# A change to a kernel

A Trainium2 kernel in Tile for eight cores. Each change is traced through the code before it is run; then its result is given, and at the end why.

## The kernel

This version passes the check below. Lines that stand in the diff are not repeated here, as marked.

~~~python
import numpy as np
import ml_dtypes
import concourse.bass as bass
import concourse.tile as tile
from concourse import mybir
F32 = mybir.dt.float32
BF16 = mybir.dt.bfloat16
OP = mybir.AluOpType
AF = mybir.ActivationFunctionType
AX = mybir.AxisListType.X
EPS = 1e-5
# ... lines 12 to 18 stand in the diff
    keep = np.arange(P)[None, :] >= m
    mask = keep.astype(np.float32)
# ... lines 21 to 80 stand in the diff
            if l == 0:
                for t in range(4):
                    nc.sync.dma_start(
# ... lines 84 to 105 stand in the diff
        )
        wq_v = wqkv[:, 0:128].rearrange("p (g j d) -> p g j d", g=4, j=4)
        pq_v = pcw[:, 0:128].rearrange("p (g j d) -> p g j d", g=4, j=4)
        wqz_v = wqz[:].rearrange("p v (g j d) -> p v g j d", g=4, j=4)
        for j in range(4):
            nc.vector.scalar_tensor_tensor(
# ... lines 112 to 122 stand in the diff
            for t in range(n):
                nc.vector.bn_stats(st[:, t, :], src(t))
                nc.vector.bn_aggr(mv[:, t, :], st[:, t, :])
            return mv
        def rstd_of(mv, n, tagp):
            ve = sp.tile([P, n], F32, name="ve", tag="ve" + tagp)
            rstd = sp.tile([P, n], F32, name="rstd", tag="rs" + tagp)
# ... lines 130 to 159 stand in the diff
                        start=True, stop=True,
                    )
                dst = qz[:, :, 2 * jj : 2 * jj + 2, :].rearrange("p t j n -> p j t n")
                if jj == 0:
# ... lines 164 to 174 stand in the diff
                else:
                    nc.tensor.matmul(pv[:, 128:256], xT[:, t, :], wkv[:, 128:256], start=True, stop=True)
                nc.scalar.activation(
# ... lines 178 to 447 stand in the diff
~~~

## The check

Each version is built for the chip and then run in the instruction-level simulator with its race detector on. The run must end, and the outputs must be finite and agree with the reference within bounds. A version can fail by a data race, a semaphore race, a deadlock, NaN or inf, wrong values, a read of memory that it has not written, or a refusal by the build. The simulator fills memory that was never written with NaN and refuses most reads of bytes that still belong to an earlier tile. Tile gives a tile its slot at its first write; tiles of one tag take their slots in the order in which the code first writes them, while other ready work may be reordered; a deadlock over slots is found when the kernel is built. The race detector takes semaphore waits and drains, with what follows from them, as order. Queue order serves between TensorE's matmuls and transposes, except in the row-tile case below; on another engine it does not order a compute instruction's write after an earlier compute instruction's read, whatever the distance. It also counts as data races, when nothing orders them, two engines on one PSUM bank and 32-partition quadrant, reads included; two matmuls from different row tiles of one tiling mode into one bank and quadrant; and two Pool instructions in which different Q7 cores both read or both write the same 16 partitions, the cores being counted from each operand's start partition. A wait on an engine's compute instruction covers its earlier compute instructions. Most reads of SBUF or PSUM bytes last written under another tensor's name are refused, padding included.

## Change 1, to the kernel above

~~~diff
--- before.py
+++ after.py
@@ -12,7 +12,14 @@
 L, E, H, F = 4, 4, 128, 512
 P = 128
 def input_shard_spec():
-    return {"L0_attn_x": (("core_a", "core_b", "hbm"), None, None)}
+    c8 = ("core_a", "core_b", "hbm")
+    return {
+        "L0_attn_x": (c8, None, None),
+        "L0_ffn_w1": (("core_a", "core_b"), "hbm", None, None),
+        "L0_ffn_b1": (("core_a", "core_b"), "hbm", None),
+        "L0_ffn_ln_g": (("core_a", "core_b"), "hbm", None),
+        "L0_ffn_ln_b": (("core_a", "core_b"), "hbm", None),
+    }
 def _consts():
     ident = np.eye(P, dtype=np.float32)
     m = np.arange(P)[:, None]
@@ -21,60 +28,74 @@
     neg = np.where(keep, 0.0, -1e38).astype(np.float32)
     bd = (np.arange(16)[None, :] == (m // 8)).astype(np.float32)
     bd = np.repeat(bd, 9, axis=1)
-    cat = np.concatenate([ident, mask, neg, bd], axis=1)
+    cat = np.concatenate([mask, neg, bd], axis=1)
     thr = np.zeros((P, 16), np.float32)
     for e in range(4):
         for f in range(4):
             thr[:, e * 4 + f] = -1e-37 if f < e else 0.0
-    return cat.astype(ml_dtypes.bfloat16), thr
+    return ident.astype(ml_dtypes.bfloat16), cat.astype(ml_dtypes.bfloat16), thr
 def kernel(tc, ins, outs):
     nc = tc.nc
     x_in = ins["L0_attn_x"]
     out = outs[0]
-    cat_np, thr_np = _consts()
+    id_np, cat_np, thr_np = _consts()
     NC_ = cat_np.shape[1]
     with (
         tc.sbuf_pool(name="const", bufs=1) as cp,
         tc.sbuf_pool(name="work", bufs=2) as wp,
-        tc.sbuf_pool(name="small", bufs=4) as sp,
-        tc.psum_pool(name="ps", bufs=2) as pp,
+        tc.sbuf_pool(name="small", bufs=6) as sp,
+        tc.psum_pool(name="psb", bufs=2) as ppb,
+        tc.psum_pool(name="psm", bufs=4) as ppm,
     ):
+        def big(shape, name):
+            return ppb.tile(shape, F32, name=name, tag="big")
+        def one(shape, name, dt=F32):
+            return ppm.tile(shape, dt, name=name, tag="m")
         xnat = cp.tile([P, 8, H], BF16, name="xnat")
         xv = x_in.rearrange("b (t p) h -> p (b t) h", p=P)
-        xres = [cp.tile([P, 4, H], BF16, name=f"xres{a}") for a in range(2)]
-        xrv = x_in.rearrange("b n h -> (b n) h").rearrange("(a p s) h -> a p s h", a=2, s=4)
+        xres = cp.tile([P, 4, 2, H], BF16, name="xres")
+        ident = cp.tile([P, P], BF16, name="ident")
         cat = cp.tile([P, NC_], BF16, name="cat")
         wqkv = cp.tile([P, 3 * H], BF16, name="wqkv")
         wo = cp.tile([P, H], BF16, name="wo")
         thr = cp.tile([P, 16], F32, name="thr")
         rw = cp.tile([P, L, E], BF16, name="rw")
         rb = cp.tile([P, L * E], BF16, name="rb")
-        gb = cp.tile([32, H], BF16, name="gb")
-        b1s = cp.tile([P, F], BF16, name="b1s")
+        gb = cp.tile([4, H], BF16, name="gb")
+        b1bc = cp.tile([P, 2, F], BF16, name="b1bc")
         b2p = cp.tile([P, L, 4, H], BF16, name="b2p")
-        w1r = [cp.tile([P, E, F], BF16, name=f"w1r{l}") for l in range(L)]
+        w1r = cp.tile([P, 2, F], BF16, name="w1r")
         w2 = [cp.tile([P, E, 4, H], BF16, name=f"w2_{l}") for l in range(L)]
+        nc.scalar.dma_start(ident[:], nc.inline_tensor(id_np, name="id_c")[:, :])
         nc.sync.dma_start(xnat[:, 0:4, :], xv[:, 0:4, :])
         nc.scalar.dma_start(wqkv[:], ins["L0_attn_wqkv"][:, :])
-        nc.scalar.dma_start(cat[:], nc.inline_tensor(cat_np, name="cat_c")[:, :])
+        nc.sync.dma_start(cat[:], nc.inline_tensor(cat_np, name="cat_c")[:, :])
         nc.sync.dma_start(xnat[:, 4:8, :], xv[:, 4:8, :])
-        nc.gpsimd.memset(b1s[:], 0.0)
-        nc.vector.memset(b2p[:], 0.0)
-        nc.gpsimd.dma_start(gb[0:16, :], ins["L0_ffn_ln_g"].rearrange("l e h -> (l e) h"))
-        nc.gpsimd.dma_start(gb[16:32, :], ins["L0_ffn_ln_b"].rearrange("l e h -> (l e) h"))
-        nc.gpsimd.dma_start(b1s[0:16, :], ins["L0_ffn_b1"].rearrange("l e f -> (l e) f"))
-        nc.sync.dma_start(xres[0][:], xrv[0])
-        nc.sync.dma_start(w1r[0][:], ins["L0_ffn_w1"][0].rearrange("e h f -> h e f"))
-        nc.scalar.dma_start(wo[:], ins["L0_attn_wo"][:, :])
-        nc.gpsimd.dma_start(rw[:], ins["L0_ffn_router_w"].rearrange("l h e -> h l e"))
+        nc.sync.dma_start(gb[0:2, :], ins["L0_ffn_ln_g"].rearrange("l e h -> (l e) h"))
+        nc.sync.dma_start(gb[2:4, :], ins["L0_ffn_ln_b"].rearrange("l e h -> (l e) h"))
+        nc.sync.dma_start(w1r[:], ins["L0_ffn_w1"].rearrange("l e h f -> h (l e) f"))
+        nc.gpsimd.dma_start(
+            b1bc[:].rearrange("p a f -> p (a f)"),
+            ins["L0_ffn_b1"].rearrange("l e f -> (l e f)").partition_broadcast(P),
+        )
+        nc.sync.dma_start(wo[:], ins["L0_attn_wo"][:, :])
+        nc.sync.dma_start(xres[:], x_in.rearrange("b (p s) h -> p b s h", s=2))
+        nc.sync.dma_start(thr[:], nc.inline_tensor(thr_np, name="thr_c")[:, :])
+        nc.sync.dma_start(rw[:], ins["L0_ffn_router_w"].rearrange("l h e -> h l e"))
         nc.gpsimd.dma_start(
             rb[:], ins["L0_ffn_router_b"].rearrange("l e -> (l e)").partition_broadcast(P)
         )
-        nc.gpsimd.dma_start(thr[:], nc.inline_tensor(thr_np, name="thr_c")[:, :])
-        nc.sync.dma_start(xres[1][:], xrv[1])
+        ones = cp.tile([P, P], BF16, name="ones")
+        nc.vector.memset(ones[:], 1.0)
+        mhalf = cp.tile([P, 8], F32, name="mhalf")
+        nc.vector.memset(mhalf[:], -0.5)
+        wqz = cp.tile([P, 4, P], BF16, name="wqz")
+        nc.gpsimd.memset(wqz[:], 0.0)
+        nc.gpsimd.memset(b2p[:], 0.0)
+        cmbp = [cp.tile([P, P], BF16, name=f"cmbp{a}") for a in range(3)]
+        for a in range(3):
+            nc.gpsimd.memset(cmbp[a][:], 0.0)
         for l in range(L):
-            if l > 0:
-                nc.sync.dma_start(w1r[l][:], ins["L0_ffn_w1"][l].rearrange("e h f -> h e f"))
             nc.sync.dma_start(
                 w2[l][:], ins["L0_ffn_w2"][l].rearrange("e (p c) h -> p e c h", c=4)
             )
@@ -84,22 +105,11 @@
                         b2p[4 * t : 4 * t + 4, :, t, :],
                         ins["L0_ffn_b2"].rearrange("l e h -> e l h"),
                     )
-        ident = cat[:, 0:128]
-        cmask = cat[:, 128:256]
-        nmask = cat[:, 256:384]
-        bdm = cat[:, 384:528]
-        ones = cp.tile([P, P], BF16, name="ones")
-        nc.gpsimd.memset(ones[:], 1.0)
-        mhalf = cp.tile([P, 8], F32, name="mhalf")
-        nc.gpsimd.memset(mhalf[:], -0.5)
-        wqz = cp.tile([P, 4, P], BF16, name="wqz")
-        nc.gpsimd.memset(wqz[:], 0.0)
-        cmbp = [cp.tile([P, P], BF16, name=f"cmbp{a}") for a in range(2)]
-        for a in range(2):
-            nc.gpsimd.memset(cmbp[a][:], 0.0)
-        nc.gpsimd.tensor_scalar(b1s[0:16, :], b1s[0:16, :], 1.0 / 128.0, 0.0, OP.mult, OP.add)
+        cmask = cat[:, 0:128]
+        nmask = cat[:, 128:256]
+        bdm = cat[:, 256:400]
         wkv = cp.tile([P, 256], BF16, name="wkv")
-        pcw = pp.tile([P, 384], F32, name="pcw", tag="y")
+        pcw = one([P, 384], "pcw")
         nc.tensor.matmul(pcw[:], ones[:], wqkv[:], start=True, stop=True)
         nc.vector.scalar_tensor_tensor(
             wkv[:], pcw[:, 128:384], -1.0 / 128.0, wqkv[:, 128:384], OP.mult, OP.add
@@ -112,11 +122,6 @@
                 wqz_v[:, j, :, j, :], pq_v[:, :, j, :], -1.0 / 128.0, wq_v[:, :, j, :],
                 OP.mult, OP.add,
             )
-        woc = cp.tile([P, H], BF16, name="woc")
-        wos = cp.tile([P, 1], F32, name="wos")
-        nc.vector.tensor_reduce(wos[:], wo[:], AX, OP.add)
-        nc.vector.tensor_scalar(wos[:], wos[:], -1.0 / 128.0, None, OP.mult)
-        nc.vector.tensor_scalar(woc[:], wo[:], wos[:], None, OP.add)
         def bn(src, n, tagp):
             st = sp.tile([P, n, 6], F32, name="st", tag="st" + tagp)
             mv = sp.tile([P, n, 2], F32, name="mv", tag="mv" + tagp)
@@ -130,30 +135,34 @@
             nc.gpsimd.tensor_scalar(ve[:], mv[:, :, 1], 1.0, EPS, OP.mult, OP.add)
             nc.gpsimd.tensor_tensor(rstd[:], ve[:], mhalf[:, 0:n], OP.pow)
             return ve, rstd
-        x1 = [cp.tile([P, 4, H], F32, name=f"x1_{a}") for a in range(2)]
-        X = [cp.tile([P, 4, H], F32, name=f"X{a}") for a in range(2)]
-        first = {}
-        def attn(a):
-            hs = slice(4 * a, 4 * a + 4)
+        x1 = cp.tile([P, 8, H], F32, name="x1")
+        X = cp.tile([P, 8, H], F32, name="X")
+        f_mup = cp.tile([P, 8], F32, name="f_mup")
+        f_r = cp.tile([P, 8], F32, name="f_r")
+        f_std = cp.tile([P, 8], F32, name="f_std")
+        f_nstd = cp.tile([P, 8], F32, name="f_nstd")
+        woc = cp.tile([P, H], BF16, name="woc")
+        def prep_wo():
+            wos = cp.tile([P, 1], F32, name="wos")
+            nc.vector.tensor_reduce(wos[:], wo[:], AX, OP.add)
+            nc.vector.tensor_scalar(wos[:], wos[:], -1.0 / 128.0, None, OP.mult)
+            nc.vector.tensor_scalar(woc[:], wo[:], wos[:], None, OP.add)
+        def prep(a):
             xT = wp.tile([P, 4, P], BF16, name="xT")
-            tp = pp.tile([P, 4, P], BF16, name="tp", tag="misc")
+            tp = one([P, 4, P], "tp", BF16)
             for t in range(4):
-                nc.tensor.transpose(tp[:, t, :], xnat[:, 4 * a + t, :], ident)
+                nc.tensor.transpose(tp[:, t, :], xnat[:, 4 * a + t, :], ident[:])
             nc.scalar.activation(xT[:], tp[:], AF.Copy)
             mv = bn(lambda t: xnat[:, 4 * a + t, :], 4, "a")
             ve, r = rstd_of(mv, 4, "a")
-            r2 = sp.tile([P, 4], F32, name="r2")
-            nc.vector.reciprocal(r2[:], ve[:])
-            se = sp.tile([P, 4], F32, name="se")
-            nc.vector.scalar_tensor_tensor(se[:], ve[:], EPS, r[:], OP.mult, OP.mult)
             xs = xT[:].rearrange("p t n -> p (t n)")
             kT = wp.tile([P, 4, P], BF16, name="kT")
             qz = wp.tile([P, 4, 4, P], BF16, name="qz")
-            pk = pp.tile([P, 4, P], F32, name="pk", tag="misc")
+            pk = one([P, 4, P], "pk")
             nc.tensor.matmul(pk[:].rearrange("p t n -> p (t n)"), wkv[:, 0:128], xs, start=True, stop=True)
             nc.scalar.activation(kT[:], pk[:], AF.Relu)
             for jj in range(2):
-                pq = pp.tile([P, 2, 4, P], F32, name="pq", tag="big")
+                pq = big([P, 2, 4, P], "pq")
                 for j2 in range(2):
                     nc.tensor.matmul(
                         pq[:, j2].rearrange("p t n -> p (t n)"), wqz[:, 2 * jj + j2, :], xs,
@@ -164,11 +173,15 @@
                     nc.scalar.activation(dst, pq[:], AF.Relu)
                 else:
                     nc.vector.tensor_scalar(dst, pq[:], 0.0, None, OP.max)
+            r2 = sp.tile([P, 4], F32, name="r2")
+            nc.vector.reciprocal(r2[:], ve[:])
+            se = sp.tile([P, 4], F32, name="se")
+            nc.vector.scalar_tensor_tensor(se[:], ve[:], EPS, r[:], OP.mult, OP.mult)
             v1 = wp.tile([P, 4, 16, 9], BF16, name="v1")
             ktok = wp.tile([P, 2, P], BF16, name="ktok")
             nc.gpsimd.tensor_copy(v1[:, :, :, 8], r[:].unsqueeze(2).to_broadcast([P, 4, 16]))
             for t in range(4):
-                pv = pp.tile([P, 256], F32, name="pv", tag="y")
+                pv = one([P, 256], "pv")
                 if t % 2 == 0:
                     nc.tensor.matmul(pv[:], xT[:, t, :], wkv[:], start=True, stop=True)
                     nc.scalar.activation(ktok[:, t // 2, :], pv[:, 0:128], AF.Relu)
@@ -178,270 +191,294 @@
                     v1[:, t, :, 0:8], pv[:, 128:256].rearrange("p (h d) -> p h d", d=8),
                     AF.Copy, scale=r2[:, t : t + 1],
                 )
-            kv = wp.tile([P, 2, 144], BF16, name="kv")
-            pkv = pp.tile([P, 2, 144], F32, name="pkv", tag="y")
-            for b in range(2):
-                nc.tensor.matmul(
-                    pkv[:, b, :], ktok[:, b, :], v1[:, 2 * b].rearrange("p h e -> p (h e)"),
-                    start=True, stop=True,
-                )
-            nc.vector.tensor_tensor(kv[:], pkv[:], bdm.unsqueeze(1).to_broadcast([P, 2, 144]), OP.mult)
-            yT_ps = pp.tile([P, 4, P], BF16, name="yTp", tag="misc")
-            yn = wp.tile([P, 4, H], BF16, name="yn")
-            for b in range(2):
-                py = pp.tile([P, 2, 16, 9], F32, name="py", tag="y")
-                for i in range(2):
-                    t = 2 * b + i
-                    sT = wp.tile([P, 4, 4, P], BF16, name="sT")
-                    psd = pp.tile([P, 2, 512], F32, name="psd", tag="big")
-                    psa = pp.tile([P, 2, 512], F32, name="psa", tag="big")
-                    for g in range(2, 4):
+            return kT, qz, v1, ktok, se
+        def batch(a, b, pr):
+            kT, qz, v1, ktok, se = pr
+            kv = wp.tile([P, 144], BF16, name="kv")
+            py = None
+            yn = wp.tile([P, 2, H], BF16, name="yn")
+            for i in range(2):
+                t = 2 * b + i
+                sT = wp.tile([P, 4, 4, P], BF16, name="sT", bufs=3)
+                psa = big([P, 2, 512], "psa")
+                psd = big([P, 2, 512], "psd")
+                for g in range(2, 4):
+                    nc.tensor.matmul(
+                        psa[:, g - 2, :].rearrange("p (j n) -> p j n", n=P), ident[:],
+                        nmask.unsqueeze(1).to_broadcast([P, 4, P]),
+                        start=True, stop=False, skip_group_check=True,
+                    )
+                for g in range(4):
+                    ps = psd if g < 2 else psa
+                    nc.tensor.matmul(
+                        ps[:, g % 2, :], kT[32 * g : 32 * g + 32, t, :],
+                        qz[32 * g : 32 * g + 32, t].rearrange("p j n -> p (j n)"),
+                        start=(g < 2), stop=True, tile_position=(32 * g, 0),
+                        skip_group_check=True,
+                    )
+                nc.vector.tensor_tensor(
+                    sT[:, 0:2].rearrange("p g j n -> p (g j) n"),
+                    psd[:].rearrange("p g (j n) -> p (g j) n", n=P),
+                    cmask.unsqueeze(1).to_broadcast([P, 8, P]),
+                    OP.mult,
+                )
+                nc.scalar.activation(
+                    sT[:, 2:4].rearrange("p g j n -> p g (j n)"), psa[:], AF.Relu
+                )
+                if i == 0:
+                    pkv = one([P, 144], "pkv")
+                    nc.tensor.matmul(
+                        pkv[:], ktok[:, b, :], v1[:, 2 * b].rearrange("p h e -> p (h e)"),
+                        start=True, stop=True,
+                    )
+                    nc.vector.tensor_tensor(kv[:], pkv[:], bdm, OP.mult)
+                    py = one([P, 2, 16, 9], "py")
+                if i == 1:
+                    for j in range(4):
                         nc.tensor.matmul(
-                            psa[:, g - 2, :].rearrange("p (j n) -> p j n", n=P), ident,
-                            nmask.unsqueeze(1).to_broadcast([P, 4, P]),
-                            start=True, stop=False, skip_group_check=True,
+                            py[:, i].rearrange("p h e -> p (h e)"), qz[:, t, j, :], kv[:],
+                            start=(j == 0), stop=False, skip_group_check=True,
                         )
-                    for g in range(4):
-                        ps = psd if g < 2 else psa
-                        nc.tensor.matmul(
-                            ps[:, g % 2, :], kT[32 * g : 32 * g + 32, t, :],
-                            qz[32 * g : 32 * g + 32, t].rearrange("p j n -> p (j n)"),
-                            start=(g < 2), stop=True, tile_position=(32 * g, 0),
-                            skip_group_check=True,
-                        )
-                    nc.vector.tensor_tensor(
-                        sT[:, 0:2].rearrange("p g j n -> p (g j) n"),
-                        psd[:].rearrange("p g (j n) -> p (g j) n", n=P),
-                        cmask.unsqueeze(1).to_broadcast([P, 8, P]),
-                        OP.mult,
-                    )
-                    nc.scalar.activation(
-                        sT[:, 2:4].rearrange("p g j n -> p g (j n)"), psa[:], AF.Relu
-                    )
-                    if i == 1:
-                        for j in range(4):
-                            nc.tensor.matmul(
-                                py[:, i].rearrange("p h e -> p (h e)"), qz[:, t, j, :], kv[:, b, :],
-                                start=(j == 0), stop=False, skip_group_check=True,
-                            )
-                    for hh in range(16):
-                        nc.tensor.matmul(
-                            py[:, i, hh, :], sT[:, hh // 4, hh % 4, :], v1[:, t, hh, :],
-                            start=(i == 0), stop=True, skip_group_check=True,
-                        )
-                den = sp.tile([P, 2, 16], F32, name="den")
-                nc.vector.tensor_tensor(
-                    den[:], py[:, :, :, 8],
-                    se[:, 2 * b : 2 * b + 2].unsqueeze(2).to_broadcast([P, 2, 16]), OP.add,
-                )
-                nc.vector.reciprocal(den[:], den[:])
-                nc.vector.tensor_tensor(
-                    yn[:, 2 * b : 2 * b + 2, :].rearrange("p t (h d) -> p (t h) d", d=8),
-                    py[:].rearrange("p t h e -> p (t h) e")[:, :, 0:8],
-                    den[:].rearrange("p t h -> p (t h)").unsqueeze(2).to_broadcast([P, 32, 8]),
-                    OP.mult,
-                )
-                for i in range(2):
-                    nc.tensor.transpose(yT_ps[:, 2 * b + i, :], yn[:, 2 * b + i, :], ident)
-            yT = wp.tile([P, 512], BF16, name="yT")
-            nc.scalar.activation(yT[:], yT_ps[:].rearrange("p t n -> p (t n)"), AF.Copy)
-            yTs = yT[:].rearrange("p (n s) -> p s n", s=4)
-            po = pp.tile([P, 4, H], F32, name="po", tag="misc")
-            for s in range(4):
+                for hh in range(16):
+                    nc.tensor.matmul(
+                        py[:, i, hh, :], sT[:, hh // 4, hh % 4, :], v1[:, t, hh, :],
+                        start=(i == 0), stop=True, skip_group_check=True,
+                    )
+            den = sp.tile([P, 2, 16], F32, name="den")
+            nc.vector.tensor_tensor(
+                den[:], py[:, :, :, 8],
+                se[:, 2 * b : 2 * b + 2].unsqueeze(2).to_broadcast([P, 2, 16]), OP.add,
+            )
+            nc.vector.reciprocal(den[:], den[:])
+            nc.vector.tensor_tensor(
+                yn[:].rearrange("p t (h d) -> p (t h) d", d=8),
+                py[:].rearrange("p t h e -> p (t h) e")[:, :, 0:8],
+                den[:].rearrange("p t h -> p (t h)").unsqueeze(2).to_broadcast([P, 32, 8]),
+                OP.mult,
+            )
+            tp2 = one([P, 2, P], "yTp", BF16)
+            for i in range(2):
+                nc.tensor.transpose(tp2[:, i, :], yn[:, i, :], ident[:])
+            yT = wp.tile([P, 256], BF16, name="yT")
+            nc.scalar.activation(yT[:], tp2[:].rearrange("p t n -> p (t n)"), AF.Copy)
+            yTs = yT[:].rearrange("p (n s) -> p s n", s=2)
+            po = one([P, 2, H], "po")
+            for s in range(2):
                 nc.tensor.matmul(po[:, s, :], yTs[:, s, :], woc[:], start=True, stop=True)
-            mv = bn(lambda t: po[:, t, :], 4, "o")
-            ve, r = rstd_of(mv, 4, "o")
-            for s in range(4):
+            bb = 2 * a + b
+            sl = slice(2 * bb, 2 * bb + 2)
+            mv = bn(lambda t: po[:, t, :], 2, "o")
+            ve, r = rstd_of(mv, 2, "o")
+            for s in range(2):
                 nc.vector.scalar_tensor_tensor(
-                    x1[a][:, s, :], po[:, s, :], r[:, s : s + 1], xres[a][:, s, :],
+                    x1[:, 2 * bb + s, :], po[:, s, :], r[:, s : s + 1], xres[:, bb, s, :],
                     OP.mult, OP.add,
                 )
-            mv = bn(lambda t: x1[a][:, t, :], 4, "x")
-            ve = sp.tile([P, 2, 4], F32, name="ve2")
-            rr = sp.tile([P, 2, 4], F32, name="rr2")
+            mv = bn(lambda t: x1[:, 2 * bb + t, :], 2, "x")
+            ve = sp.tile([P, 2, 2], F32, name="ve2")
+            rr = sp.tile([P, 2, 2], F32, name="rr2")
             nc.gpsimd.tensor_scalar(ve[:, 0], mv[:, :, 1], 1.0 + EPS, EPS * EPS, OP.mult, OP.add)
             nc.gpsimd.tensor_scalar(ve[:, 1], mv[:, :, 1], 1.0, EPS, OP.mult, OP.add)
             nc.gpsimd.tensor_tensor(
                 rr[:].rearrange("p a b -> p (a b)"), ve[:].rearrange("p a b -> p (a b)"),
-                mhalf[:], OP.pow,
-            )
-            sq = sp.tile([P, 4], F32, name="sq")
+                mhalf[:, 0:4], OP.pow,
+            )
+            nc.gpsimd.tensor_copy(f_r[:, sl], rr[:, 0])
+            sq = sp.tile([P, 2], F32, name="sq")
             nc.gpsimd.tensor_tensor(sq[:], ve[:, 0], rr[:, 0], OP.mult)
-            mup = sp.tile([P, 4], F32, name="mup0")
-            nc.gpsimd.tensor_tensor(mup[:], mv[:, :, 0], sq[:], OP.subtract)
-            std = sp.tile([P, 4], F32, name="std0")
-            nc.gpsimd.tensor_tensor(std[:], sq[:], rr[:, 1], OP.mult)
-            mup0 = sp.tile([P, 4], F32, name="mup00")
-            nc.gpsimd.tensor_scalar(mup0[:], std[:], -1.0, 0.0, OP.mult, OP.add)
-            nmr = sp.tile([P, 4], F32, name="nmr")
+            nc.gpsimd.tensor_tensor(f_mup[:, sl], mv[:, :, 0], sq[:], OP.subtract)
+            nc.gpsimd.tensor_tensor(f_std[:, sl], sq[:], rr[:, 1], OP.mult)
+            nc.gpsimd.tensor_scalar(f_nstd[:, sl], f_std[:, sl], -1.0, 0.0, OP.mult, OP.add)
+            nmr = sp.tile([P, 2], F32, name="nmr")
             nc.gpsimd.tensor_tensor(nmr[:], mv[:, :, 0], rr[:, 1], OP.mult)
             nc.gpsimd.tensor_scalar(nmr[:], nmr[:], -1.0, 0.0, OP.mult, OP.add)
-            for s in range(4):
+            for s in range(2):
                 nc.gpsimd.tensor_scalar(
-                    X[a][:, s, :], x1[a][:, s, :], rr[:, 1, s : s + 1], nmr[:, s : s + 1],
+                    X[:, 2 * bb + s, :], x1[:, 2 * bb + s, :], rr[:, 1, s : s + 1], nmr[:, s : s + 1],
                     OP.mult, OP.add,
                 )
-            first[a] = (x1[a], mup, rr[:, 0], std, mup0)
-        w1f = [cp.tile([P, E, 4, P], BF16, name=f"w1f{l}") for l in range(L)]
-        gT = cp.tile([P, 16], F32, name="gT")
-        bT = cp.tile([P, 16], F32, name="bT")
+        w1m = cp.tile([P, 2, 4, P], BF16, name="w1m")
+        w1a = cp.tile([P, 8, 2, 4, P], BF16, name="w1a")
+        gT = cp.tile([P, 2], F32, name="gT")
+        bT = cp.tile([P, 2], F32, name="bT")
         cs = cp.tile([P, 16], F32, name="cs")
-        def fold_prep():
-            pgb = pp.tile([P, 32], BF16, name="pgb", tag="y")
-            nc.tensor.transpose(pgb[:], gb[:], ident[0:32, 0:32])
-            nc.vector.tensor_copy(gT[:], pgb[:, 0:16])
-            nc.vector.tensor_tensor(bT[:], pgb[:, 16:32], gT[:], OP.subtract)
+        def fold(cc, sem):
+            pgb = one([P, 4], "pgb", BF16)
+            nc.tensor.transpose(pgb[:], gb[:], ident[0:4, 0:4])
+            nc.vector.tensor_copy(gT[:], pgb[:, 0:2])
+            nc.vector.tensor_tensor(bT[:], pgb[:, 2:4], gT[:], OP.subtract)
             nc.vector.tensor_scalar(bT[:], bT[:], 1.0 / 128.0, None, OP.mult)
-            pcs = pp.tile([P, 16], F32, name="pcs", tag="y")
+            for k in range(2):
+                Cm = wp.tile([P, P], BF16, name="Cm")
+                nc.gpsimd.tensor_scalar(
+                    Cm[:], ident[:], gT[:, k : k + 1], bT[:, k : k + 1], OP.mult, OP.add
+                )
+                pf = one([P, F], "pf")
+                nc.tensor.matmul(pf[:], Cm[:], w1r[:, k, :], start=True, stop=True)
+                nc.vector.scalar_tensor_tensor(
+                    w1m[:, k],
+                    b1bc[:, k].rearrange("p (i c) -> p c i", c=4),
+                    1.0 / 128.0,
+                    pf[:].rearrange("p (i c) -> p c i", c=4),
+                    OP.mult, OP.add,
+                )
+            inc = cc.remote_dma_broadcast_einops(
+                w1a[:].rearrange("p r k c i -> p r (k c i)"),
+                w1m[:].rearrange("p k c i -> p (k c i)"), remote_sem=sem,
+                repeat="R p f -> S p R f",
+            )
+            cc.wait_inc(sem, inc, acquire=[w1a[:]])
+        def router_prep():
+            pcs = one([P, 16], "pcs")
             nc.tensor.matmul(pcs[:], ones[:], rw[:].rearrange("p l e -> p (l e)"), start=True, stop=True)
             nc.vector.tensor_copy(cs[:], pcs[:])
-        def fold(l):
-            for e in range(E):
-                le = l * E + e
-                Cm = wp.tile([P, P], BF16, name="Cm")
-                nc.gpsimd.tensor_scalar(
-                    Cm[:], ident, gT[:, le : le + 1], bT[:, le : le + 1], OP.mult, OP.add
-                )
-                pf = pp.tile([P, F], F32, name="pf", tag="misc")
-                nc.tensor.matmul(
-                    pf[:], ident[:, le : le + 1].to_broadcast([P, P]), b1s[:], start=True, stop=False
-                )
-                nc.tensor.matmul(pf[:], Cm[:], w1r[l][:, e, :], start=False, stop=True)
-                nc.any.tensor_copy(w1f[l][:, e], pf[:].rearrange("p (q c) -> p c q", c=4))
-        def step(a, l):
-            xh = X[a]
+        def step(t0, n, l, cmb):
+            src = x1 if l == 0 else X
+            ts = slice(t0, t0 + n)
             if l == 0:
-                src, mup, rstd, std, mup_l = first[a]
+                mup, rstd, std, mup_l = f_mup[:, ts], f_r[:, ts], f_std[:, ts], f_nstd[:, ts]
             else:
-                src = xh
-                mv = bn(lambda t: xh[:, t, :], 4, "m")
-                ve, r = rstd_of(mv, 4, "m")
+                mv = bn(lambda t: X[:, t0 + t, :], n, "m")
+                ve, r = rstd_of(mv, n, "m")
                 rstd = r[:]
-                std = sp.tile([P, 4], F32, name="std")
-                nc.gpsimd.tensor_tensor(std[:], ve[:], rstd, OP.mult)
-                mup = sp.tile([P, 4], F32, name="mup")
-                nc.gpsimd.tensor_tensor(mup[:], mv[:, :, 0], std[:], OP.subtract)
-                mup_l = mup
-            u = wp.tile([P, 4, H], BF16, name="u")
-            tp = pp.tile([P, 4, P], BF16, name="tpu", tag="misc")
-            for t in range(4):
+                std_t = sp.tile([P, n], F32, name="std")
+                nc.gpsimd.tensor_tensor(std_t[:], ve[:], rstd, OP.mult)
+                mup_t = sp.tile([P, n], F32, name="mup")
+                nc.gpsimd.tensor_tensor(mup_t[:], mv[:, :, 0], std_t[:], OP.subtract)
+                std = std_t[:]
+                mup = mup_l = mup_t[:]
+            u = wp.tile([P, n, H], BF16, name="u")
+            tp = one([P, n, P], "tpu", BF16)
+            for t in range(n):
                 nc.vector.tensor_scalar(
-                    u[:, t, :], src[:, t, :], mup[:, t : t + 1], rstd[:, t : t + 1],
+                    u[:, t, :], src[:, t0 + t, :], mup[:, t : t + 1], rstd[:, t : t + 1],
                     OP.subtract, OP.mult,
                 )
-                nc.tensor.transpose(tp[:, t, :], u[:, t, :], ident)
-            uT = wp.tile([P, 4, P], BF16, name="uT")
-            nc.scalar.activation(uT[:], tp[:], AF.Copy)
+                nc.tensor.transpose(tp[:, t, :], u[:, t, :], ident[:])
+            uT = wp.tile([P, n, P], BF16, name="uT")
+            nc.vector.tensor_copy(uT[:], tp[:])
             us = uT[:].rearrange("p t n -> p (t n)")
-            plg = pp.tile([P, 4, E], F32, name="plg", tag="misc")
-            for t in range(4):
+            plg = one([P, n, E], "plg")
+            for t in range(n):
                 nc.tensor.matmul(plg[:, t, :], uT[:, t, :], rw[:, l, :], start=True, stop=True)
-            lb = sp.tile([P, 4, E], F32, name="lb")
+            lb = sp.tile([P, n, E], F32, name="lb")
             nc.gpsimd.tensor_tensor(
-                lb[:], mup_l[:].unsqueeze(2).to_broadcast([P, 4, E]),
-                cs[:, 4 * l : 4 * l + 4].unsqueeze(1).to_broadcast([P, 4, E]), OP.mult,
+                lb[:], mup_l.unsqueeze(2).to_broadcast([P, n, E]),
+                cs[:, 4 * l : 4 * l + 4].unsqueeze(1).to_broadcast([P, n, E]), OP.mult,
             )
             nc.gpsimd.tensor_tensor(
-                lb[:], lb[:], rb[:, 4 * l : 4 * l + 4].unsqueeze(1).to_broadcast([P, 4, E]), OP.add
-            )
-            lg = sp.tile([P, 4, E], F32, name="lg")
-            nc.vector.tensor_tensor(
-                lg[:], plg[:], std[:].unsqueeze(2).to_broadcast([P, 4, E]), OP.mult
+                lb[:], lb[:], rb[:, 4 * l : 4 * l + 4].unsqueeze(1).to_broadcast([P, n, E]), OP.add
+            )
+            lg = sp.tile([P, n, E], F32, name="lg")
+            nc.vector.tensor_tensor(
+                lg[:], plg[:], std.unsqueeze(2).to_broadcast([P, n, E]), OP.mult
             )
             nc.vector.tensor_tensor(lg[:], lg[:], lb[:], OP.add)
-            D = sp.tile([P, 4, E, E], F32, name="D")
-            nc.vector.tensor_tensor(
-                D[:], lg[:].unsqueeze(2).to_broadcast([P, 4, E, E]),
-                lg[:].unsqueeze(3).to_broadcast([P, 4, E, E]), OP.subtract,
+            D = sp.tile([P, n, E, E], F32, name="D")
+            nc.vector.tensor_tensor(
+                D[:], lg[:].unsqueeze(2).to_broadcast([P, n, E, E]),
+                lg[:].unsqueeze(3).to_broadcast([P, n, E, E]), OP.subtract,
             )
             nc.vector.tensor_tensor(
                 D[:], D[:],
-                thr[:].rearrange("p (e f) -> p e f", f=E).unsqueeze(1).to_broadcast([P, 4, E, E]),
+                thr[:].rearrange("p (e f) -> p e f", f=E).unsqueeze(1).to_broadcast([P, n, E, E]),
                 OP.is_gt,
             )
-            rank = sp.tile([P, 4, E], F32, name="rank")
+            rank = sp.tile([P, n, E], F32, name="rank")
             nc.vector.tensor_reduce(rank[:], D[:], AX, OP.add)
-            msk = sp.tile([P, 4, E], F32, name="msk")
+            msk = sp.tile([P, n, E], F32, name="msk")
             nc.vector.tensor_scalar(msk[:], rank[:], 1.5, 0.5, OP.is_lt, OP.mult)
-            ml = sp.tile([P, 4, E], F32, name="ml")
+            ml = sp.tile([P, n, E], F32, name="ml")
             nc.vector.tensor_tensor(ml[:], msk[:], lg[:], OP.mult)
-            sm = sp.tile([P, 4], F32, name="sm")
+            sm = sp.tile([P, n], F32, name="sm")
             nc.vector.tensor_reduce(sm[:], ml[:], AX, OP.add)
             nc.vector.tensor_tensor(
-                ml[:], lg[:], sm[:].unsqueeze(2).to_broadcast([P, 4, E]), OP.subtract
-            )
-            th = sp.tile([P, 4, E], F32, name="th")
+                ml[:], lg[:], sm[:].unsqueeze(2).to_broadcast([P, n, E]), OP.subtract
+            )
+            th = sp.tile([P, n, E], F32, name="th")
             nc.scalar.activation(th[:], ml[:], AF.Tanh)
-            comb = sp.tile([P, 4, E], F32, name="comb")
+            comb = sp.tile([P, n, E], F32, name="comb")
             nc.vector.scalar_tensor_tensor(comb[:], th[:], 1.0, msk[:], OP.add, OP.mult)
-            nc.gpsimd.tensor_copy(cmbp[a][:, 0:16], comb[:].rearrange("p t e -> p (t e)"))
+            nc.gpsimd.tensor_copy(cmb[:, 0 : 4 * n], comb[:].rearrange("p t e -> p (t e)"))
             def bias2():
-                pct = pp.tile([P, P], BF16, name="pct", tag="misc")
-                nc.tensor.transpose(pct[:], cmbp[a][:], ident)
+                pct = one([P, P], "pct", BF16)
+                nc.tensor.transpose(pct[:], cmb[:], ident[:])
                 combT = sp.tile([P, P], BF16, name="combT")
                 nc.scalar.activation(combT[:], pct[:], AF.Copy)
-                pb2 = pp.tile([P, 4, H], F32, name="pb2", tag="misc")
-                for t in range(4):
+                pb2 = one([P, n, H], "pb2")
+                for t in range(n):
                     nc.tensor.matmul(pb2[:, t, :], combT[:], b2p[:, l, t, :], start=True, stop=True)
-                sb2 = wp.tile([P, 4, H], F32, name="sb2")
+                sb2 = wp.tile([P, n, H], F32, name="sb2")
                 nc.scalar.activation(sb2[:], pb2[:], AF.Copy)
-                for t in range(4):
-                    nc.gpsimd.tensor_tensor(xh[:, t, :], xh[:, t, :], sb2[:, t, :], OP.add)
+                for t in range(n):
+                    nc.gpsimd.tensor_tensor(X[:, t0 + t, :], X[:, t0 + t, :], sb2[:, t, :], OP.add)
+            nt = n * P
             for e in range(E):
-                hT = wp.tile([P, 4, 512], BF16, name="hT")
-                for cc in range(2):
-                    ph = pp.tile([P, 2, 512], F32, name="ph", tag="big")
-                    for c2 in range(2):
+                hT = wp.tile([P, 4, nt], BF16, name="hT")
+                cpt = 1024 // nt
+                for c0 in range(0, 4, cpt):
+                    ph = big([P, cpt, nt], "ph")
+                    for c2 in range(cpt):
                         nc.tensor.matmul(
-                            ph[:, c2, :], w1f[l][:, e, 2 * cc + c2, :], us, start=True, stop=True
+                            ph[:, c2, :], w1a[:, 2 * l + e // 2, e % 2, c0 + c2, :], us,
+                            start=True, stop=True,
                         )
-                    nc.scalar.activation(hT[:, 2 * cc : 2 * cc + 2, :], ph[:], AF.Gelu)
-                py = pp.tile([P, 4, H], F32, name="pyy", tag="y")
-                for t in range(4):
+                    nc.scalar.activation(hT[:, c0 : c0 + cpt, :], ph[:], AF.Gelu)
+                py = one([P, n, H], "pyy")
+                for t in range(n):
                     for c in range(4):
                         nc.tensor.matmul(
                             py[:, t, :], hT[:, c, t * P : (t + 1) * P], w2[l][:, e, c, :],
                             start=(c == 0), stop=(c == 3),
                         )
-                for t in range(4):
+                for t in range(n):
                     nc.vector.scalar_tensor_tensor(
-                        xh[:, t, :], py[:, t, :], comb[:, t, e : e + 1], xh[:, t, :],
+                        X[:, t0 + t, :], py[:, t, :], comb[:, t, e : e + 1], X[:, t0 + t, :],
                         OP.mult, OP.add,
                     )
                 if e == 1:
                     bias2()
-        mine = [cp.tile([P, 4, H], BF16, name=f"mine{a}") for a in range(2)]
-        every = [cp.tile([P, 8, 4 * H], BF16, name=f"every{a}") for a in range(2)]
-        def final(a, cc, sem):
-            xh = X[a]
-            mv = bn(lambda t: xh[:, t, :], 4, "f")
-            ve, r = rstd_of(mv, 4, "f")
-            for t in range(4):
+        mine = [cp.tile([P, 2, H], BF16, name=f"mine{b}") for b in range(4)]
+        every = [cp.tile([P, 8, 2 * H], BF16, name=f"every{b}") for b in range(4)]
+        ov = out.rearrange("(r b) (p s) h -> b p r (s h)", r=8, s=2)
+        def final(b, cc, sem):
+            mv = bn(lambda t: X[:, 2 * b + t, :], 2, "f")
+            ve, r = rstd_of(mv, 2, "f")
+            for t in range(2):
                 nc.vector.tensor_scalar(
-                    xh[:, t, :], xh[:, t, :], mv[:, t, 0:1], r[:, t : t + 1],
+                    X[:, 2 * b + t, :], X[:, 2 * b + t, :], mv[:, t, 0:1], r[:, t : t + 1],
                     OP.subtract, OP.mult,
                 )
-                nc.gpsimd.tensor_tensor(mine[a][:, t, :], xh[:, t, :], x1[a][:, t, :], OP.add)
+                nc.gpsimd.tensor_tensor(mine[b][:, t, :], X[:, 2 * b + t, :], x1[:, 2 * b + t, :], OP.add)
             inc = cc.remote_dma_broadcast_einops(
-                every[a][:], mine[a][:].rearrange("p t h -> p (t h)"), remote_sem=sem,
+                every[b][:], mine[b][:].rearrange("p t h -> p (t h)"), remote_sem=sem,
                 repeat="R p f -> S p R f",
             )
-            cc.wait_inc(sem, inc, acquire=[every[a][:]])
-            ov = out.rearrange("b n h -> (b n) h").rearrange("(r a p s) h -> a p r (s h)", r=8, a=2, s=4)
+            cc.wait_inc(sem, inc, acquire=[every[b][:]])
             for q in range(2):
                 eng = nc.sync if q == 0 else nc.scalar
-                eng.dma_start(ov[a][:, 4 * q : 4 * q + 4], every[a][:, 4 * q : 4 * q + 4])
-        fold_prep()
-        attn(0)
-        fold(0)
-        attn(1)
+                eng.dma_start(ov[b][:, 4 * q : 4 * q + 4], every[b][:, 4 * q : 4 * q + 4])
         with tc.collective(
-            replica_groups=[list(range(8))], shared_outs=[every[0][:], every[1][:]], sems=2
+            replica_groups=[list(range(8))],
+            shared_outs=[w1a[:]] + [ev[:] for ev in every], sems=5,
         ) as cc:
+            pr0 = prep(0)
+            fold(cc, cc.sems[4])
+            prep_wo()
+            batch(0, 0, pr0)
+            pr1 = prep(1)
+            batch(0, 1, pr0)
+            batch(1, 0, pr1)
+            batch(1, 1, pr1)
+            router_prep()
             for l in range(L):
-                for a in range(2):
-                    step(a, l)
-                    if a == 0 and l + 1 < L:
-                        fold(l + 1)
-            for a in range(2):
-                final(a, cc, cc.sems[a])
+                step(0, 4, l, cmbp[0])
+                if l == L - 1:
+                    final(0, cc, cc.sems[0])
+                    final(1, cc, cc.sems[1])
+                    step(4, 2, l, cmbp[1])
+                    final(2, cc, cc.sems[2])
+                    step(6, 2, l, cmbp[2])
+                    final(3, cc, cc.sems[3])
+                else:
+                    step(4, 4, l, cmbp[1])
~~~

### Trace

1. The diff, hunk by hunk.
- Shard spec: w1, b1, ln_g and ln_b become per-core shards of one layer and two experts.
- Constants and pools: `ident` gets its own tile and DMA, and `cat` shrinks to 400 columns. PSUM is split into `big` (2 slots) and `m` (4 slots), and `small` gets 6 slots.
- Loads: `gb` is [4,H], `b1bc` [P,2,F], `w1r` [P,2,F], `xres` [P,4,2,H]. Several loads change queue, and there are three `cmbp`.
- Statistics: `x1` and `X` become single [P,8,H] tiles, with `f_mup`, `f_r`, `f_std`, `f_nstd`.
- `attn` is split into `prep` and `batch`. `sT` gets 3 slots; `kv`, `py`, `yn` and `po` become per-batch.
- `fold` computes two experts and broadcasts `w1m` into every core's `w1a` on `sems[4]`.
- `step(t0, n, l, cmb)` takes a variable width. `final` runs per batch with four `every` tiles. The collective opens first, with 5 semaphores.

2. Does PSUM fit? `big` tiles are [P,2,512] or [P,2,4,P] F32, 4096 bytes or two banks, so two slots take 4 banks. The largest `m` tiles, among them `pk` and `pf`, take 2048 bytes, so four slots take 4 banks. That is 8 of 8. At nt=256, `cpt = 1024 // nt` is 4 and `ph` is [P,4,256], again 4096 bytes; each matmul's 1024 bytes stay in one bank. SBUF: `w2` 16384, `w1a` 16384, `every` 16384 and work tiles of a few tens of KiB per partition stay far below the limit.

3. Do the shards land where `step` reads them? With x split over (core_a, core_b, hbm), rank r has layer r//2 and expert half r%2, given a 4 by 2 split of [4,4,...]. The reader is `w1a[:, 2 * l + e // 2, e % 2, c0 + c2, :]`. For l=0,e=0 it reads rank 0,k=0; for l=1,e=3 rank 3,k=1; for l=3,e=3 rank 7,k=1. The layouts agree. The mesh sizes are not printed, but `ov` with r=8 uses the same rank order as x.

4. Is the folded weight right? `pgb` [P,4] receives a transpose of `gb` with `ident[0:4, 0:4]`; columns 0:2 are gains and 2:4 biases. `Cm` is ident*g + (b-g)/128. The product gives g[h']·w1 plus a column sum of (b-g)·w1/128, and the vector op adds b1/128. Since `mup` is mean minus std, u sums to 128 over h, so both constants come out whole. The view `(i c) -> c i` with c=4 puts f = 4i+c at [c,i], matching `w2`'s `(p c) h`. The vector op reads one PSUM operand, `pf`; `b1bc` is in SBUF.

5. Could a `w1a` read pass the remote writes? `cc.wait_inc(sem, inc, acquire=[w1a[:]])` stands before every `step`, and `w1a[:]` is in `shared_outs`. The acquire makes the PE reads depend on the wait. Each core's send comes before its own wait, and the only data that the send reads is local `w1m`, so likely no cycle of cores forms. `sems[4]` is used once and `sems[0..3]` once each, so no increment can meet another wait. The helper's internals are not printed; `every` uses the same calls.

6. Slots over `m`: in `batch` the first writes run pkv, py, tp2, po. `py` stays held through trip i=1, which takes only `big` slots, freed by the `sT` evacuations. In `step` they run tp, plg, pyy, pyy, pct, pb2, pyy, pyy; each is freed by a Vector or Scalar read needing no later `m` tile. `prep(1)` runs while `pr0` is live: `kT`, `qz`, `v1`, `ktok` have two slots for two live tiles, and `se` has six. No cycle appears.

7. The accumulation bits in `py`: trip i=0 writes sixteen 9-column blocks with start=True, none accumulated afterwards. Trip i=1 begins with `start=(j == 0)` over 144 columns, clearing the bank's bits but not py[:,0]'s data, as the Trainium skill says of PSUM. j=1..3 and the sixteen hh matmuls then add. `kv` is written at i=0 and read only at i=1.

8. Row tiles: g=0 and g=1 go to psd banks 0 and 1, g=2 and g=3 to psa banks 0 and 1, so no two row tiles share a bank within a trip. A slot's next use waits for its evacuation. The full-array mask matmuls into psa precede them in queue order and are not row tiles of the same mode.

9. Does the stale tail of `cmbp[1]` matter? For l=0..2, columns 0:16 are written; at l=3 `step(4, 2, l, cmbp[1])` writes only 0:8, leaving layer 2 values in 8:16. `b2p[:, l, t, :]` for t=0,1 is nonzero only on rows 0..3 and 4..7, by `b2p[4 * t : 4 * t + 4, :, t, :]` over the memset zeros. The stale finite values multiply zero. `cmbp[2]` is zeroed beyond 0:8.

10. Token order: `yT` is [P,256] and `"p (n s) -> p s n"` with s=2 gives token 2n+s on partition n. `xres` from `b (p s) h` and `ov` from `(p s) h` agree. Column 2·bb+s of `x1`, `X` and `f_*` covers bb=0..3, and `step(0,4)` reads 0..3, written by batches 0 and 1. `mhalf[:, 0:4]` matches the 2×2 `ve`.

11. Dtypes on moved queues: `gb` and `rw` leave gpsimd for sync, and a cast during DMA is allowed only from GpSimd. If those inputs were float32 the build would refuse. `wo`, `wqkv`, `w1` and `b2` already load as BF16 on HWDGE queues, and `thr` is F32 to F32, so one bf16 input dtype is likely though its line is not printed.

12. Weighing: no certain fault was found. The riskiest new access is the PE read of `w1a`, closed by `cc.wait_inc(sem, inc, acquire=[w1a[:]])`. The remaining doubts are the input dtypes behind moved loads and the helper's treatment of a five-dimensional shared output. The forecast is that the version passes.

Verdict before the run: it passes the check (chance of passing: 77 in 100).

### Result

The version passed the check.

## Why change 1 passed

A near version read memory that it had not written, or went out of bounds:

~~~text
concourse.bass_interp.WorkerFailure: Worker process crashed during simulation: 1 (exit code 1), 2 (exit code 1), 3 (exit code 1), 4 (exit code 1), 5 (exit code 1), 6 (exit code 1), 7 (exit code 1), 8 (exit code 1)
Worker 1 raised RuntimeError: Attempt to read data for sbuf tensor woc_175 (id: 36) accessed memory that's uninitialized
(The other workers' errors are in this exception's `raised`, and on stderr.)
~~~

From that version to this one:

~~~diff
--- before.py
+++ after.py
@@ -465,7 +465,7 @@
             pr0 = prep(0)
             fold(cc, cc.sems[4])
+            prep_wo()
             batch(0, 0, pr0)
             pr1 = prep(1)
-            prep_wo()
             batch(0, 1, pr0)
             batch(1, 0, pr1)
~~~

The change splits `attn` into `prep` and `batch` and moves the centring of `wo` into a function. `woc` is now only declared in the main body (`woc = cp.tile([P, H], BF16, name="woc")`); its bytes are written when `prep_wo()` is called. The first reader is the `po` matmul in `batch`: `nc.tensor.matmul(po[:, s, :], yTs[:, s, :], woc[:], start=True, stop=True)`. Tile takes dependencies from the order in which the code writes the accesses, so a write that comes later in the code cannot be waited for by an earlier read.

In this version `prep_wo()` stands before `batch(0, 0, pr0)`, so the read depends on `nc.vector.tensor_scalar(woc[:], wo[:], wos[:], None, OP.add)`. The near version calls it after `prep(1)`, with `batch(0, 0, pr0)` already traced. Its message names `woc_175` as uninitialized, and does not name the reading instruction; but the `po` matmul is the only instruction in the code that reads `woc`, and the first batch's is the only one that stands before `prep_wo()` there. The rule comes from the check (unwritten memory is refused) and the message.

The new weight exchange holds as well: the wait itself holds no engine, but `acquire=[w1a[:]]` makes this core's later reads of `w1a` wait for the count.

On a chip. No chip run of this version is shown, and a pass in the simulator leaves that open.

The trace in hindsight. The forecast was right, but the trace missed the deciding place: no step follows `woc` from its declaration through `prep_wo()` to the `po` matmul. Step 5 closed the other main risk, `w1a`, by its acquire. Step 4's "u sums to 128 over h" is true apart from rounding: with rstd = (var+EPS)^-0.5 and std = (var+EPS)·rstd, that part is exact for l ≥ 1, and for l = 0 `sq` times `rr[:, 0]` gives 1 too, so the claim stands. Step 1 is false in counting `py` among the tiles that become per-batch: before the change it was already taken once per batch, inside `for b in range(2):`; of the four tiles named there only `kv`, `yn` and `po` changed in this. Steps 3 and 11 rested on unprinted mesh and input dtypes, step 5 on the helper; the pass settles all three.

To carry over. When a change moves a tile's initialisation into a function, compare the place of its call with the first read of that tile in code order, since a declaration alone writes nothing.
